# A change to a kernel

A Trainium2 kernel in raw Bass. Each change is traced through the code before it is run; then its result is given, and at the end why.

## The inputs

From the reference program:

~~~python
kernel_name = 'mk_vit_tower_postln_d2_tok_img512_r4_1fc5e0'
~~~

The reference program's inputs, by name, type and shape:

~~~text
x: float32 [32, 3, 96, 96]
L0_tok_W_main: float32 [64, 768]
L0_tok_b_main: float32 [64]
L0_tok_W_sx: float32 [16, 768]
L0_tok_b_sx: float32 [16]
L0_tok_W_sy: float32 [16, 768]
L0_tok_b_sy: float32 [16]
L0_tok_ln_g: float32 [128]
L0_tok_ln_b: float32 [128]
L0_attn_ke_w1: float32 [128, 128]
L0_attn_ke_b1: float32 [128]
L0_attn_ke_w2: float32 [128, 64]
L0_attn_ke_b2: float32 [64]
L0_attn_qe_w1: float32 [128, 128]
L0_attn_qe_b1: float32 [128]
L0_attn_qe_w2: float32 [128, 64]
L0_attn_qe_b2: float32 [64]
L0_attn_amp_w: float32 [128, 64]
L0_attn_amp_b: float32 [64]
L0_attn_v_w: float32 [128, 128]
L0_attn_v_b: float32 [128]
L0_attn_ln_g: float32 [128]
L0_attn_ln_b: float32 [128]
L0_attn_out_w: float32 [128, 128]
L0_attn_out_b: float32 [128]
L0_ffn_gamma: float32 [128]
L0_ffn_beta: float32 [128]
L0_ffn_Wd: float32 [64, 128, 128]
L0_ffn_spline_bases: float32 [64, 128, 16]
L0_ffn_spline_slopes: float32 [64, 128, 16]
L0_ffn_Wu: float32 [64, 128, 128]
L0_ffn_scale: float32 [64]
L1_attn_W_qkvb: float32 [1544, 128]
L1_attn_W_o: float32 [128, 512]
L1_attn_ln_g: float32 [128]
L1_attn_ln_b: float32 [128]
L1_ffn_gate_w: float32 [8, 128]
L1_ffn_w1: float32 [8, 512, 128]
L1_ffn_w2: float32 [8, 128, 512]
L1_ffn_w3: float32 [8, 512, 128]
L1_ffn_sw1: float32 [512, 128]
L1_ffn_sw2: float32 [128, 512]
~~~

## The kernel

This version passes the check below. Parts that the changes do not touch are left out, as marked.

~~~python
from contextlib import ExitStack
import concourse.bass as bass
from concourse import mybir
from concourse.alu_op_type import AluOpType as ALU
F32 = mybir.dt.float32
BF16 = mybir.dt.bfloat16
I32 = mybir.dt.int32
U8 = mybir.dt.uint8
ACT = mybir.ActivationFunctionType
X = mybir.AxisListType.X
D = 128
NIMG, NPATCH = 32, 36
# ... lines 13 to 29 left out
CONST = [("ident", 128), ("maskimg", PI), ("maskU", 32), ("maskS", 128), ("triS", 128), ("triI", 128),
# ... lines 31 to 40 left out
CAT, NCONST = places()
def vit_kernel(nc, A, out, stop=99, dbg=None):
    with ExitStack() as ctx:
# ... lines 44 to 46 left out
        C = {n: cst[:, a:b] for n, (a, b) in CAT.items()}
# ... lines 48 to 61 left out
        gate = sb("gate", [128, E1])
        tokw = sb("tokw", [128, KC * 256])
        sw1, sw2 = tokw[:, 0:INNER], tokw[:, INNER:2 * INNER]
        attw = sb("attw", [128, 7 * 128])
        qkvw = sb("qkvw", [128, 3 * 512 + 8])
        wo = sb("wo", [128, 4 * 128])
        ball = sb("ball", [128, 4 * NI + 2 * (N + 128)])
        B = [ball[:, i * NI:(i + 1) * NI] for i in range(4)]
        B += [ball[:, 4 * NI + i * (N + 128):4 * NI + (i + 1) * (N + 128)] for i in range(2)]
        HA = sb("HA", [128, TI, 128])
        HB = sb("HB", [128, TI, 128])
        stats = sb("stats", [128, TI, 6])
        mv = sb("mv", [128, TI, 2])
        rstd = sb("rstd", [128, TI])
        mhalf = sb("mhalf", [128, TI])
        zb = sb("zb", [128, 512], BF16)
        oneb = sb("oneb", [128, 128], BF16)
        trib = sb("trib", [128, 128], BF16)
        sgT = sb("sgT", [128, N], BF16)
        tsum = sb("tsum", [128, E0])
        csum = sb("csum", [128, 8])
        tsig8 = sb("tsig8", [128, E0], BF16)
        csigb = sb("csigb", [128, E0], BF16)
        key = sb("key", [128, NT, E0])
        kmax = sb("kmax", [128, NT])
        wtop = sb("wtop", [128, NT])
        oh = sb("oh", [128, NT, 2, E0], BF16)
        rk = sb("rk", [128, NT, E0])
        small = sb("small", [128, 16])
        srow = sb("srow", [128, E0])
        pos = sb("pos", [128, NT])
        ohs = sb("ohs", [128, N], BF16)
        k64 = sb("k64", [128, 6, E0])
        offs = sb("offs", [128, E0 + NOV], I32)
        ovx = sb("ovx", [128, NOV], I32)
        hb = sb("hb", [128, 2, 128])
        scl = sb("scl", [128, NT])
        masks = sb("masks", [128, 2, N], U8)
        upper = sb("upper", [128, N], U8)
        B5u = regA[:, 8192:8192 + N + 128]
        picked = regA[:, 0:2 * N].rearrange("p (v n) -> p v n", v=2)
        def per_slot(base, k):
            return base[:, k * 1024:(k + 1) * 1024].rearrange("p (h f) -> p h f", h=NH)
        feat = [regA[:, a:a + 4096].rearrange("p (v h f) -> p v h f", v=2, h=16) for a in (0, 4096)]
        vals = regA[:, 8192:8704].rearrange("p (h e) -> p h e", h=NH)
        outs = regA[:, 8704:9216].rearrange("p (h e) -> p h e", h=NH)
        featT = regW[:, 0:4096].rearrange("p (h v f) -> p h v f", h=NH, v=2)
        xT = regW[:, 4096:4096 + N]
        inverse_T = [regW[:, a:a + 4096] for a in (5248, 9344)]
        relus = regW[:, 13440:13440 + 16 * 130].rearrange("p (h f) -> p h f", h=16)
        scores = regW[:, 16032:16288].rearrange("p (h t) -> p h t", h=NH)
        smm = [per_slot(ball, k) for k in range(6)]
        scaled_mask = [ball[:, a:a + 256].rearrange("p (h t) -> p h t", h=NH) for a in (6656, 6912)]
        homes = [attw[:, 0:512], tokw[:, 1024:1536], sgT[:, 0:1024].bitcast(F32), ohs[:, 0:1024].bitcast(F32),
                 regW[:, 15520:16032], ball[:, 6144:6656]]
        rhs_v = [t.rearrange("p (h e) -> p h e", h=NH) for t in homes]
        gk4, lower = sb("gk4", [128, NH * 128]), sb("lower", [128, NH * 128])
        ov_wd, ov_wu = gk4, lower
        lower3 = lower.rearrange("p (t s) -> p t s", s=32)
        term = k64.rearrange("p a b -> p (a b)")
        delta = rk.rearrange("p a b -> p (a b)")[:, 0:NH * 65].rearrange("p (h e) -> p h e", h=NH)
        outT = key.rearrange("p a b -> p (a b)")[:, 0:512]
        sums9 = sb("sums9", [128, NT, 16])
        junk = sb("junk", [128, 4, 2, 128], BF16)
        hscs = sb("hscs", [128, NT, 6, NH])
        beta = sb("beta", [128, NT, NH])
        gs = regA[:, 0:4 * N]
        sg = regA[:, 4608:5632].rearrange("p (u i) -> p u i", u=2)
        gg = regA[:, 5632:6656].rearrange("p (u i) -> p u i", u=2)
        ov1 = regW[:, 13312:16384].rearrange("p (u w i) -> p u w i", u=2, w=3)
        sh_early = regA[:, 7808:7808 + 6 * 128]
        h3T = regA[:, 6656:6656 + N]
        yrows = B[4][:, 0:N].rearrange("p (t d) -> p t d", d=128)
        unperm = [regW[:, k * N:(k + 1) * N] for k in range(3)] + [regW[:, 5760 + k * N:5760 + (k + 1) * N] for k in range(2)]
        unperm += [B[i][:, 0:N] for i in (1, 2, 0, 5)]
        ps = ctx.enter_context(nc.psum_tensor("ps", [128, 4096], F32))
        def bank(b, n=512, p=128):
            return ps[0:p, b * 512:b * 512 + n]
        S = {}
        def sems(*names):
            for n in names:
                S[n] = ctx.enter_context(nc.semaphore(n))
        sems("in_const", "in_tok", "in_patches0", "in_patches1", "in_patches2", "in_wd", "in_wu", "in_att", "in_tab", "in_qkv", "in_ffn", "in_ffn2", "stored")
        sems("dve_step", "act_step", "pool_step", "consts_made", "pads_zero", "var_ready", "rstd_ready")
        sems("tok_ps", "tok_own", "tok_used", "h0_ready", "job_ps", "job_act", "job_dve", "z_abs", "ln_ready", "phase_abs", "phase_held", "sines", "kq_ready",
             "retr_ready", "h1_ready", "h1b_ready", "z1_ready", "dve_h1b", "tab_rest", "y_final", "sgT_ready", "sig_ready", "key_ps", "key_used")
        sems("oh_ready", "rank_ps", "cnt_ready", "start_ps", "route_cols", "rows_ps", "pair_cols", "late_ps", "slots_ready", "pairs_ps", "pairs_ready",
             "perm_made", "perm_used", "unperm_made", "unsort_ps", "unsort_used", "tile_var", "tile_rstd", "hb_ready", "twice_ready", "sorted_ps", "sorted_ready", "win_ps", "upper_ps", "win_copied", "upper_copied", "upper_ready", "merged", "u_ready", "cell_ready", "first_cells", "cells_free", "ov0_ready", "yT_ps",
             "accs_copied", "hn_ready", "posrow_ready")
        sems("tab_split", "tab_high", "tab_low", "tab_ps", "tab_used", "mask_ready", "mask_used", "hs_ready", "h2_ready", "h2T_ready", "rows_used")
        sems("qk_ps", "v_ps", "relu_done", "vb_done", "prod_done", "ft_ps", "ft_done", "gram_ps", "beta_ps", "beta_done", "xT_ps", "xT_done",
             "sums_step", "hsc_done", "hm_done", "gk_done", "sc_done", "smm_done", "diag_zero", "inv_done", "e_ps", "delta_done",
             "o_ps", "o_done", "ot_ps", "ot_done", "y_ps", "y_done", "l1_step", "rv_done")
        sems("h3_ready", "h3T_ready", "gate_ps", "s1_ps", "s1_used", "sh_ps", "sh_early_ps", "sh_early_done", "sh_added", "up_ps", "silu_done", "up_used", "g_done",
             "y1_ps", "y1_copied", "ov_up_ready", "ov_down_ready", "ffn_wd_used", "h3T_ps", "top_ready", "wtop_exp", "es_copied")
        block = ctx.enter_context(nc.Block())
        count = {}
        HG = E0 // 2 // GRP
        LG = NOV // GRP
        def window_starts(eng, a, n):
            return nc.values_load_multi_w_load_instructions(
                offs[0:1, a:a + n], engines=[eng.engine], min_val=0, max_val=N,
                skip_runtime_bounds_check_because="slots, from counts of the N tokens, or N for the padding")[1]
        def late_weights(eng, a, n, top):
            return nc.values_load_multi_w_load_instructions(
                ovx[0:1, a:a + n], engines=[eng.engine], min_val=0, max_val=top,
                skip_runtime_bounds_check_because="an expert's number times its width, zero for unused windows")[1]
        def post(ins, name):
            ins.then_inc(S[name], 1)
            count[name] = count.get(name, 0) + 1
        def done(eng, ins, name):
            post(ins, name)
            eng.wait_ge(S[name], count[name])
        JOBS = [("tokT", 0, "act"), ("tokT", 1, "act"), ("h0T", 0, "act"), ("w1k", 0, "act"), ("w1q", 0, "act"), ("tokT", 2, "act"),
                ("amp", 0, "dve"), ("v", 0, "dve"), ("h0T", 1, "act"), ("w1k", 1, "act"), ("w1q", 1, "act"), ("amp", 1, "dve"),
                ("v", 1, "dve"), ("h0T", 2, "act"), ("w1k", 2, "act"), ("w1q", 2, "act"), ("amp", 2, "dve"), ("v", 2, "dve")]
        JOBS += [("w2k", g, "act") for g in range(3)] + [("w2q", g, "act") for g in range(3)]
        JOBS += [("score", 0, "dve"), ("retr", 0, "dve"), ("score", 1, "dve"), ("retr", 1, "dve"), ("rnT", 0, "act"), ("att", 0, "dve"),
                 ("score", 2, "dve"), ("retr", 2, "dve"), ("rnT", 1, "act"), ("att", 1, "dve"), ("rnT", 2, "act"), ("att", 2, "dve")]
        JOBS += [(what, g, "act") for what in ("h1T", "h1B", "z1T") for g in range(3)]
        JOB = {(what, g): n for n, (what, g, _) in enumerate(JOBS)}
        def wait_used(eng, n):
            mine = JOBS[n][2]
            eng.wait_ge(S["job_" + mine], sum(j[2] == mine for j in JOBS[:n + 1]))
        def wait_full(eng, what, g):
            n = JOB[what, g]
            eng.wait_ge(S["job_ps"], n + 1)
            return job_bank(n)
        def job_bank(n):
            return ((n + 6) % 8) * 512
        QK_BANK, V_BANK, G_BANK = 5, 7, 2
        FT_BANK = [3, 4]
        E_BANK, O_BANK, OT_BANK, Y_BANK = 0, (1, 0), 1, 0
        GROUPS = [(0, 3), (3, 6), (6, 9)]
        LAG = 5
        SLOTS = NT + LAG
        GROUP = [g for g, (a, b) in enumerate(GROUPS) for _ in range(a, b)]
        STEPS = {3: ((1, 8), (8, 16)), 4: ((16, 23), (23, 31)), 6: ((1, 8), (8, 16)), 7: ((16, 23), (23, 31)),
                 9: ((1, 8), (8, 16)), 10: ((16, 23), (23, 31))}
        FIRST6 = ((0, 6), (6, 9))
        SHARED = [(i, *cg) for i, cg in enumerate([(c, g) for c in range(4) for g in range(2)] + [(c, 2) for c in range(4)])]
        UNSORT_BANK = [2, 5]
        XT_BANK = [0, 1, 0]
        def shared_bank(n):
            return (5 if n < 8 else 6) + n % 2
        def upto(eng, name, n):
            if n > 0:
                eng.wait_ge(S[name], n)
        @block.sync
        def _(sp):
            def load(dst, src, name):
                sp.dma_start(dst, src).then_inc(S[name], 16)
            load(tokw[:], A["tokw"], "in_tok")
            for g, (a, b) in enumerate(TILES4):
                load(patches[:, :, a * PI:b * PI], A["patches"][:, :, a * PI:b * PI], f"in_patches{g}")
                if g == 0:
                    load(rows[:], A["rows"].partition_broadcast(128), "in_const")
                    load(cst[:], A["consts"], "in_const")
                    load(cols[:], A["cols"], "in_const")
                    load(scale_row[:], A["scale"].partition_broadcast(128), "in_const")
            load(attw[:], A["attw"], "in_att")
            load(wd, A["wd"], "in_wd")
            load(wu, A["wu"], "in_wu")
            load(qkvw[:], A["qkvw"], "in_qkv")
            load(wo[:], A["wo"], "in_qkv")
            load(gate[:], A["gate"], "in_qkv")
            sp.wait_ge(S["tok_ps"], 6)
# ... lines 229 to 238 left out
            if stop < 5:
                for n, v in (("in_wd", 16), ("in_wu", 16), ("in_att", 16), ("in_tab", 32), ("in_qkv", 48)):
                    sp.wait_ge(S[n], v)
            if stop == 1:
                sp.wait_ge(S["h0_ready"], 3)
                sp.dma_start(dbg[0:PI, :], HA[0:PI, :, :].rearrange("p a b -> p (a b)")).then_inc(S["stored"], 16)
            elif stop == 2:
                wait_used(sp, JOB["h1B", 2])
                sp.dma_start(dbg[:, 0:N], HB[:, 0:NT, :].rearrange("p a b -> p (a b)")).then_inc(S["stored"], 16)
            elif stop == 3:
                sp.wait_ge(S["h2_ready"], NT)
                sp.dma_start(dbg[:, 0:N], HA[:, 0:NT, :].rearrange("p a b -> p (a b)")).then_inc(S["stored"], 16)
            elif stop == 4:
                sp.wait_ge(S["h3_ready"], NT)
                sp.dma_start(dbg[:, 0:N], HB[:, 0:NT, :].rearrange("p a b -> p (a b)")).then_inc(S["stored"], 16)
            else:
                sp.wait_ge(S["y_final"], NT)
                sp.dma_start(out, HA[:, 0:NT, :]).then_inc(S["stored"], 16)
            sp.wait_ge(S["stored"], 16)
        @block.tensor
        def _(pe):
            I = C["ident"]
            def tokenize(g, far):
                a, b = TILES4[g]
                w = (b - a) * PI
                for k in range(KC):
                    last = nc.tensor.matmul(ps[:, (2 * g + far) * 512:(2 * g + far) * 512 + w],
                                            tokw[:, k * 256 + far * 128:k * 256 + far * 128 + 128],
                                            patches[:, k, a * PI:b * PI], start=(k == 0), stop=(k == KC - 1))
                post(last, "tok_ps")
            def job(what, g):
                n = JOB[what, g]
                assert n == count.get("job_ps", 0)
                if n >= 8:
                    wait_used(pe, n - 8)
                elif n >= 6:
                    pe.wait_ge(S["tok_used"], 3)
                elif n >= 2:
                    pe.wait_ge(S["tok_used"], 2)
                return job_bank(n)
            def tiles_T(what, g, src, p, groups, w):
                a, b = groups[g]
                o = job(what, g)
                for t in range(a, b):
                    last = nc.tensor.transpose(ps[:, o + (t - a) * w:o + (t - a) * w + w], src[0:p, t, :], I[0:p, 0:p])
                post(last, "job_ps")
            def columns(what, g, w, src):
                a, b = TILES4[g]
                o = job(what, g)
                post(nc.tensor.matmul(ps[:, o:o + (b - a) * PI], w, src[:, a * PI:b * PI], start=True, stop=True), "job_ps")
            def rows_of(what, g, left, right):
                a, b = TILES4[g]
                o = job(what, g)
                for t in range(a, b):
                    r = right(t)
                    w = r.shape[-1]
                    last = nc.tensor.matmul(ps[0:PI, o + (t - a) * w:o + (t - a + 1) * w], left(t), r, start=True, stop=True)
                post(last, "job_ps")
            def tile_of(buf, p=128):
                return lambda t: buf[0:p, t * PI:(t + 1) * PI]
            def att_w(i):
                return attw[:, i * 128:(i + 1) * 128]
            def tokens_back(g):
                pe.wait_ge(S["tok_used"], g + 1)
                if g == 0:
                    pe.wait_ge(S["in_const"], 64)
                a, b = TILES4[g]
                o = job("tokT", g)
                for t in range(a, b):
                    last = nc.tensor.transpose(ps[0:PI, o + (t - a) * 128:o + (t - a) * 128 + 128],
                                               B[1][:, t * PI:(t + 1) * PI], I)
                post(last, "job_ps")
            def first_layers(g):
                pe.wait_ge(S["h0_ready"], g + 1)
                if g == 0:
                    pe.wait_ge(S["in_att"], 16)
                tiles_T("h0T", g, HA, PI, TILES4, PI)
                wait_used(pe, JOB["h0T", g])
                columns("w1k", g, att_w(0), B[0])
                columns("w1q", g, att_w(1), B[0])
# ... lines 319 to 324 stand in the diff
                tokenize(g, 0)
                if g == 1:
                    tokens_back(0)
                tokenize(g, 1)
            tokens_back(1)
            if stop == 1:
                tokens_back(2)
                return
            first_layers(0)
            tokens_back(2)
            amplitudes_values(0)
            first_layers(1)
            amplitudes_values(1)
            first_layers(2)
            amplitudes_values(2)
            for g in range(3):
                wait_used(pe, JOB["w1k", g])
                columns("w2k", g, att_w(2), B[1])
            for g in range(3):
                wait_used(pe, JOB["w1q", g])
                columns("w2q", g, att_w(3), B[2])
            def score(g):
                pe.wait_ge(S["kq_ready"], g + 1)
                rows_of("score", g, tile_of(B[3]), tile_of(B[4]))
            def retrieve(g):
                wait_used(pe, JOB["score", g])
                wait_used(pe, JOB["v", g])
                rows_of("retr", g, tile_of(B[5], PI), lambda t: HB[0:PI, t, :])
            def out_layer(g):
                pe.wait_ge(S["retr_ready"], g + 1)
                tiles_T("rnT", g, HB, PI, TILES4, PI)
                wait_used(pe, JOB["rnT", g])
                rows_of("att", g, tile_of(B[1]), lambda t: att_w(6))
            score(0)
            retrieve(0)
            score(1)
            retrieve(1)
            out_layer(0)
            score(2)
            retrieve(2)
            out_layer(1)
            out_layer(2)
            for g in range(3):
                pe.wait_ge(S["h1_ready"], g + 1)
                tiles_T("h1T", g, HA, PI, TILES4, PI)
            wait_used(pe, JOB["h1T", 2])
            for g in range(3):
                tiles_T("h1B", g, B[0][:, 0:N].rearrange("p (t n) -> p t n", n=128), 128, TILES9, 128)
            if stop == 2:
                return
            for g in range(3):
                pe.wait_ge(S["z1_ready"], g + 1)
                tiles_T("z1T", g, HA, 128, TILES9, 128)
            pe.wait_ge(S["sig_ready"], 1)
            wait_used(pe, JOB["z1T", 2])
            for t in range(NT):
                for i, w in enumerate((tsig8, csigb)):
                    last = nc.tensor.matmul(ps[:, t * E0:(t + 1) * E0], sgT[:, t * 128:(t + 1) * 128], w[:],
                                            start=(i == 0), stop=(i == 1))
            post(last, "key_ps")
            def position_rows(o):
                for j in range(NT):
                    last = nc.tensor.matmul(ps[:, o + j * 128:o + (j + 1) * 128], pos[:, j:j + 1].to_broadcast([128, 128]),
                                            I, start=True, stop=True)
                post(last, "rows_ps")
            def route_and_sort(E, r, dup, src, meanwhile=lambda n: None):
                pe.wait_ge(S["oh_ready"], r + 1)
                for j in range(NT):
                    for i in range(j + 1):
                        nc.tensor.matmul(ps[:, j * E:(j + 1) * E], trib[:] if i == j else oneb[:], oh[:, i, 0, 0:E],
                                         start=(i == 0), stop=(i == j))
                M = dup * E
                for i in range(NT):
                    last = nc.tensor.matmul(ps[0:M, 1024:1025], oh[:, i, 0:dup, 0:E], oneb[:, 0:1],
                                            start=(i == 0), stop=(i == NT - 1))
                post(last, "rank_ps")
                pe.wait_ge(S["cnt_ready"], r + 1)
                cnt = small[0:E, 0:1]
                tri = C["triS"][0:E, 0:E]
                for d in range(dup):
# ... lines 405 to 407 left out
                for j in range(NT):
                    if j == 3:
# ... lines 410 to 412 left out
                        nc.tensor.matmul(ps[0:NOV, o:o + E], late.to_broadcast([E, NOV]), C["triI"][0:E, 0:E], start=True, stop=True)
# ... lines 414 to 472 left out
            pe.wait_ge(S["pads_zero"], 1)
# ... lines 474 to 598 left out
            def shared_up(count_):
                for _ in range(count_):
# ... lines 601 to 724 left out
        def _(act):
# ... lines 726 to 761 left out
            post(nc.scalar.activation(B[0][:], B[0][:], ACT.Ln, bias=C["one"]), "ln_ready")
# ... lines 763 to 769 left out
            for a, b in TILES4:
                for i in range(2):
                    v = B[3 + i][:, a * PI:b * PI]
                    post(nc.scalar.activation(v, v, ACT.Sin, bias=C["sin_bias"], scale=C["sin_scale"]), "sines")
# ... lines 774 to 828 left out
            for g in range(1, GRID):
                if g >= 3:
                    act.wait_ge(S["tab_used"], 3 * (g - 2))
                post(nc.scalar.activation(masks[:, g % 2, :], B[1][:, 0:N], ACT.Relu, bias=C["from_cell"][:, g:g + 1]), "mask_ready")
# ... lines 833 to 880 left out
            def shared_up(n):
                _, c, g = SHARED[n]
# ... lines 883 to 958 left out
        def _(pool):
            done(pool, nc.gpsimd.memset(mhalf[:], -0.5), "pool_step")
            nc.gpsimd.memset(zb[:], 0.0).then_inc(S["consts_made"], 1)
            nc.gpsimd.memset(oneb[:], 1.0).then_inc(S["consts_made"], 1)
            def inv_sqrt(p, a, b):
                n = count.get("rstd_ready", 0) + 1
                pool.wait_ge(S["var_ready"], n)
                post(nc.gpsimd.tensor_tensor(rstd[0:p, a:b], rstd[0:p, a:b], mhalf[0:p, a:b], ALU.pow), "rstd_ready")
            nc.gpsimd.memset(B[4][:, NI:], 0.0).then_inc(S["pads_zero"], 1)
# ... lines 968 to 982 left out
            post(nc.gpsimd.tensor_tensor(tab_lo, tab, tab_lo, ALU.subtract), "tab_split")
            pool.wait_ge(S["in_wd"], 16)
            pool.wait_ge(S["in_wu"], 16)
            pool.wait_ge(S["pairs_ready"], 1)
            at = late_weights(pool, 0, NOV, (E0 - 1) * 128)
            for w, dst in ((wd, ov_wd), (wu, ov_wu)):
                for i in range(NOV):
                    last = nc.gpsimd.tensor_copy(dst[:, i * 128:(i + 1) * 128], w[:, bass.ds(at[i], 128)])
                post(last, "ov0_ready")
            def tile_inv_sqrt(n, i):
                pool.wait_ge(S["tile_var"], n)
                post(nc.gpsimd.tensor_tensor(rstd[:, i:i + 1], rstd[:, i:i + 1], mhalf[:, 0:1], ALU.pow), "tile_rstd")
            def unsort(n0):
                for i in range(NT):
                    tile_inv_sqrt(n0 + i + 1, i)
            unsort(0)
            if stop == 3:
                return
            def decay_mask(j):
                pool.wait_ge(S["hsc_done"], j + 1)
                upto(pool, "gk_done", j - 1)
                if j == 0:
                    pool.wait_ge(S["unsort_ps"], NT)
                nc.gpsimd.tensor_tensor(scaled_mask[j % 2], C["maskU"].unsqueeze(1).to_broadcast([128, NH, 32]),
                                        hscs[:, j, 2, :].unsqueeze(2).to_broadcast([128, NH, 32]), ALU.mult).then_inc(S["hm_done"], 1)
            def scaled_values(j):
                pool.wait_ge(S["sums_step"], 4 * j + 4)
                pool.wait_ge(S["vb_done"], j + 1)
                upto(pool, "e_ps", j - 5)
                nc.gpsimd.tensor_tensor(rhs_v[j % 6], vals, sums9[:, j, 8:16].unsqueeze(2).to_broadcast([128, NH, 64]),
                                        ALU.mult).then_inc(S["rv_done"], 1)
            def score_mask(j):
                pool.wait_ge(S["sc_done"], j + 1)
                upto(pool, "o_ps", 2 * (j - 5))
                nc.gpsimd.tensor_tensor(smm[j % 6].rearrange("p h (b t) -> p h b t", b=4),
                                        scores.unsqueeze(2).to_broadcast([128, NH, 4, 32]),
                                        C["maskS"].rearrange("p (b t) -> p b t", b=4).unsqueeze(1).to_broadcast([128, NH, 4, 32]),
                                        ALU.mult).then_inc(S["smm_done"], 1)
            def clear_inverse(k):
                o = k % 4 * 1024
                nc.gpsimd.memset(inverse_T[k // 4][:, o:o + 1024], 0.0).then_inc(S["diag_zero"], 1)
            for j in range(SLOTS + 1):
                b = j - LAG
                if b >= 1:
                    tile_inv_sqrt(NT + 2 * b - 1, b - 1)
                if 1 <= j <= NT:
                    score_mask(j - 1)
                if b >= 1:
                    tile_inv_sqrt(NT + 2 * b, b - 1)
                if j < NT:
                    decay_mask(j)
                    scaled_values(j)
                if j < 4:
                    clear_inverse(2 * j)
                    clear_inverse(2 * j + 1)
                if 0 <= b < NT:
                    nc.gpsimd.tensor_tensor(hb[:, b % 2, :], HA[:, b, :], R["l1_b"], ALU.add).then_inc(S["hb_ready"], 1)
            if stop > 4:
                pool.wait_ge(S["sh_early_done"], 1)
                pool.wait_ge(S["perm_used"], 2 * NT)
                post(nc.gpsimd.tensor_tensor(HB[:, 0:6, :], HB[:, 0:6, :], sh_early.rearrange("p (t d) -> p t d", d=128), ALU.add),
                     "sh_added")
                unsort(3 * NT)
        @block.vector
        def _(dve):
            def step(ins):
                done(dve, ins, "dve_step")
            def norm(src, dst, p, a, b):
                for i in range(a, b):
                    last = nc.vector.bn_stats(stats[0:p, i, :], src[0:p, i, :])
                step(last)
                for i in range(a, b):
                    last = nc.vector.bn_aggr(mv[0:p, i, :], stats[0:p, i, :])
                step(last)
                post(nc.vector.tensor_scalar(rstd[0:p, a:b], mv[0:p, a:b, 1], EPS, None, ALU.add), "var_ready")
                dve.wait_ge(S["rstd_ready"], count["var_ready"])
                for i in range(a, b):
                    last = nc.vector.tensor_scalar(dst[0:p, i, :], src[0:p, i, :], mv[0:p, i, 0:1], rstd[0:p, i:i + 1],
                                                   ALU.subtract, ALU.mult)
                return last
            def over_tiles(row, p, t):
                return row[0:p, :].unsqueeze(1).to_broadcast([p, t, 128])
            dve.wait_ge(S["in_const"], 64)
            nc.vector.tensor_copy(trib[:], C["triS"]).then_inc(S["consts_made"], 1)
            def shifted_channels(g):
                a, b = TILES4[g]
                dve.wait_ge(S["tok_own"], g + 1)
                own = B[1][:, a * PI:b * PI]
                far = ps[:, (2 * g + 1) * 512:(2 * g + 1) * 512 + (b - a) * PI]
                for q in range(4):
                    p = slice(32 * q, 32 * q + 16)
                    if q < 2:
                        x, y = own[p].rearrange("p (m j) -> p m j", j=6), far[p].rearrange("p (m j) -> p m j", j=6)
                    else:
                        x, y = own[p].rearrange("p (b i) -> p b i", i=36), far[p].rearrange("p (b i) -> p b i", i=36)
                    s1 = 1 if q < 2 else 6
                    if q % 2 == 0:
                        x, y = x[:, :, :-s1], y[:, :, s1:]
                    else:
                        x, y = x[:, :, s1:], y[:, :, :-s1]
                    last = nc.vector.tensor_tensor(x, y, x, ALU.add)
                post(last, "tok_used")
            def token_norm(g):
                a, b = TILES4[g]
                wait_used(dve, JOB["tokT", g])
                step(norm(HA, HA, PI, a, b))
                h = HA[0:PI, a:b, :]
                step(nc.vector.tensor_tensor(h, h, over_tiles(R["tok_g"], PI, b - a), ALU.mult))
                post(nc.vector.tensor_tensor(h, h, over_tiles(R["tok_b"], PI, b - a), ALU.add), "h0_ready")
            def amplitudes_values(g):
                a, b = TILES4[g]
                o = wait_full(dve, "amp", g)
                post(nc.vector.tensor_scalar(B[5][:, a * PI:b * PI], ps[:, o:o + (b - a) * PI], Cc["amp_b"], None, ALU.add), "job_dve")
                o = wait_full(dve, "v", g)
                post(nc.vector.tensor_tensor(HB[0:PI, a:b, :], ps[0:PI, o:o + (b - a) * 128].rearrange("p (t d) -> p t d", d=128),
                                             over_tiles(R["v_b"], PI, b - a), ALU.add), "job_dve")
            shifted_channels(0)
            token_norm(0)
            shifted_channels(1)
            token_norm(1)
            shifted_channels(2)
            token_norm(2)
            if stop == 1:
                dve.wait_ge(S["h0_ready"], 3)
                return
            for g in range(3):
                amplitudes_values(g)
            dve.wait_ge(S["in_wd"], 16)
            step(nc.vector.tensor_reduce(tsum[:], wd.rearrange("p (t h) -> p t h", h=128), X, ALU.add))
            def sign(dst, src, tmp, times):
                step(nc.vector.tensor_scalar(tmp, src, 0.0, times, ALU.is_gt, ALU.mult))
                step(nc.vector.tensor_scalar(src, src, 0.0, times, ALU.is_lt, ALU.mult))
                step(nc.vector.tensor_tensor(dst, tmp, src, ALU.subtract))
            sign(tsig8[:], tsum[:], srow[:], 8.0)
            step(nc.vector.tensor_reduce(csum[:], tsig8[:].rearrange("p (c j) -> p c j", j=8), X, ALU.add))
            sign(small[:, 8:16], csum[:], small[:, 0:8], 8.0 * 4096.0)
            done(dve, nc.vector.tensor_copy(csigb[:].rearrange("p (c j) -> p c j", j=8), small[:, 8:16].unsqueeze(2).to_broadcast([128, 8, 8])), "sig_ready")
            dve.wait_ge(S["ln_ready"], 1)
            step(nc.vector.scalar_tensor_tensor(B[0][:], B[5][:, 0:NI], 0.0, B[0][:], ALU.max, ALU.add))
            for i in range(2):
                wait_used(dve, JOB["w2q" if i else "w2k", 2])
                held = B[3 + i][64:128, 0:NI]
                post(nc.vector.tensor_scalar(held, held, BELOW1, -BELOW1, ALU.min, ALU.max), "phase_held")
            def keys_queries(g):
                a, b = TILES4[g]
                c = slice(a * PI, b * PI)
                for i in range(2):
                    dve.wait_ge(S["sines"], 2 * g + i + 1)
                    last = nc.vector.scalar_tensor_tensor(B[3 + i][:, c], B[0][:, c], 0.1, B[3 + i][:, c], ALU.add, ALU.mult)
                post(last, "kq_ready")
            def retrieval(g):
                a, b = TILES4[g]
                o = wait_full(dve, "score", g)
                post(nc.vector.tensor_tensor(B[5][0:PI, a * PI:b * PI].rearrange("p (t l) -> p t l", l=PI),
                                             ps[0:PI, o:o + (b - a) * PI].rearrange("p (t l) -> p t l", l=PI),
                                             C["maskimg"][0:PI, :].unsqueeze(1).to_broadcast([PI, b - a, PI]), ALU.mult), "job_dve")
                o = wait_full(dve, "retr", g)
                post(nc.vector.tensor_scalar(HB[0:PI, a:b, :], ps[0:PI, o:o + (b - a) * 128].rearrange("p (t d) -> p t d", d=128),
                                             C["invnorm"][0:PI, :], None, ALU.mult), "job_dve")
                wait_used(dve, JOB["retr", g])
                post(norm(HB, HB, PI, a, b), "retr_ready")
            def attention_out(g):
                a, b = TILES4[g]
                h = HA[0:PI, a:b, :]
                o = wait_full(dve, "att", g)
                post(nc.vector.scalar_tensor_tensor(h, h, 2.0, ps[0:PI, o:o + (b - a) * 128].rearrange("p (t d) -> p t d", d=128),
                                                    ALU.mult, ALU.add), "job_dve")
# ... lines 1150 to 1168 left out
            step(nc.vector.tensor_tensor(key[:], ps[:, 0:NT * E0].rearrange("p (t e) -> p t e", e=E0),
                                         C["keybias"].unsqueeze(1).to_broadcast([128, NT, E0]), ALU.add))
# ... lines 1171 to 1175 left out
            def perm_to(r, a, b):
                for j in range(a, b):
# ... lines 1178 to 1180 left out
                    post(nc.vector.tensor_scalar(B[1 + j % 2][:, 0:N], C["slot"], pos[:, j:j + 1], None, ALU.is_equal), "perm_made")
            def route(E, r, dup, weight):
# ... lines 1183 to 1194 left out
                step(nc.vector.tensor_scalar(k64[0:E, 0, 0:8], C["tile_end"][0:E, :], small[0:E, 0:1], None, ALU.is_lt, ALU.add,
# ... lines 1196 to 1200 left out
                kc = C["kcol"][0:NOV, :]
# ... lines 1202 to 1205 left out
                step(nc.vector.scalar_tensor_tensor(k64[0:NOV, 1, 0:E], ps[0:NOV, o + 128:o + 128 + E], C["k128"][0:NOV, :], in_k,
                                                    ALU.subtract, ALU.mult, accum_out=small[0:NOV, 11:12]))
                step(nc.vector.scalar_tensor_tensor(k64[0:NOV, 2, 0:E], C["expert1"][0:NOV, 0:E], 1.0, in_k, ALU.mult, ALU.mult,
# ... lines 1209 to 1218 left out
                if r == 0:
                    step(nc.vector.tensor_scalar(ohs[0:M, :], C["slot"][0:M, :], small[0:M, 1:2], None, ALU.is_ge))
                    done(dve, nc.vector.scalar_tensor_tensor(ohs[0:M, :], C["slot"][0:M, :], small[0:M, 2:3], ohs[0:M, :],
                                                             ALU.is_lt, ALU.mult), "slots_ready")
            def make_unperm(r):
                dve.wait_ge(S["posrow_ready"], r + 1)
                for s_ in range(NT):
                    if s_ == NT - 1:
                        dve.wait_ge(S["yT_ps"], r + 1)
                    post(nc.vector.tensor_scalar(unperm[s_], B[3][:, 0:N], C["slotcol"][:, s_:s_ + 1], None, ALU.is_equal), "unperm_made")
# ... lines 1229 to 1256 left out
            step(nc.vector.tensor_scalar(upper[:], C["slot"], srow[:, E0 // 2:E0 // 2 + 1], None, ALU.is_ge))
# ... lines 1258 to 1382 left out
            for j in range(SLOTS + 1):
# ... lines 1384 to 1402 left out
                if j in STEPS:
                    solve_rows(*STEPS[j][1])
                    if STEPS[j][1][1] == 31:
                        from_lanes(max(g for g, (_, e) in enumerate(GROUPS) if e <= j))
# ... lines 1407 to 1416 left out
            step(nc.vector.tensor_tensor(lg, lg, C["prefer"].unsqueeze(1).to_broadcast([128, NT, E1]), ALU.mult))
# ... lines 1418 to 1441 left out
def pack(a):
# ... lines 1443 to 1466 left out
    bm, bx, by = (a[n].reshape(-1, 16) for n in ("L0_tok_b_main", "L0_tok_b_sx", "L0_tok_b_sy"))
# ... lines 1468 to 1498 left out
    c["triS"] = i < j
# ... lines 1500 to 1514 left out
    o["consts"] = np.concatenate([np.asarray(c[n], f) for n, _ in CONST], axis=1)
# ... lines 1516 to 1527 left out
~~~

## The check

Each version is built for the chip and then run in the instruction-level simulator with its race detector on. The run must end, and the outputs must be finite and agree with the reference within bounds. A version can fail by a data race, a semaphore race, a deadlock, NaN or inf, wrong values, a read of memory that it has not written, or a refusal by the build. The simulator fills memory that was never written with NaN and refuses most reads of bytes that still belong to an earlier tile.

## Change 1, to the kernel above

~~~diff
--- before.py
+++ after.py
@@ -319,6 +319,9 @@
             def amplitudes_values(g):
                 columns("amp", g, att_w(4), B[0])
                 rows_of("v", g, tile_of(B[0]), lambda t: att_w(5))
+            pe.wait_ge(S["consts_made"], 2)
+            for _ in range(16):
+                nc.tensor.matmul(ps[:, 3584:4096], oneb[:], zb[:], start=True, stop=True)
             pe.wait_ge(S["in_tok"], 16)
             for g in range(3):
                 pe.wait_ge(S[f"in_patches{g}"], 16)
~~~

### Trace

1. The single hunk sits in the tensor block, after `amplitudes_values` is defined and before `pe.wait_ge(S["in_tok"], 16)`. It adds `pe.wait_ge(S["consts_made"], 2)` and sixteen matmuls, each with stationary `oneb[:]`, moving `zb[:]`, output `ps[:, 3584:4096]`, and `start=True, stop=True`. No new buffer or semaphore appears, and no increment is attached.

2. Operands. `oneb` is [128, 128] BF16 and `zb` is [128, 512] BF16, both in SBUF. The output is 128 x 512 fp32. Columns 3584 to 4095 are 512 * 4 = 2048 bytes starting at 3584 / 512 = bank 7, so the output is exactly one bank. The two inputs share a dtype and a contraction of 128. The Trainium skill's PSUM page allows one matmul output of up to one bank, so each matmul is legal.

3. Does the output disturb other users of bank 7? `tokenize(g, far)` writes bank 2g + far, so g = 0, 1, 2 covers banks 0 to 5. `job_bank(n)` is ((n + 6) % 8) * 512: job 0 goes to bank 6 and job 1 (`tokT`, 1) to bank 7. Job 1 is issued by the same tensor queue much later, and the TensorE page states that matmuls start and complete in program order. Job 1's reader needs `job_ps` at 2, which is incremented after the dummy matmuls. No printed ScalarE or VectorE access to bank 7 comes before that. The later transposes overwrite what the dummies left. This closes.

4. Accumulation. All sixteen carry `start=True`, so each overwrites its bank and no partial sum is open at that time. The values are 1 * 0 summed, finite zeros. `tokenize` groups stand in other banks, outside the zero region. Nothing numeric follows from the dummies.

5. Who writes `oneb` and `zb`? The pool block has `done(pool, nc.gpsimd.memset(mhalf[:], -0.5), "pool_step")`, then `nc.gpsimd.memset(zb[:], 0.0).then_inc(S["consts_made"], 1)`, then `nc.gpsimd.memset(oneb[:], 1.0).then_inc(S["consts_made"], 1)`. If only these counted, the value 2 would mean both tiles are written.

6. Who else increments `consts_made`? The vector block has `dve.wait_ge(S["in_const"], 64)` and then `nc.vector.tensor_copy(trib[:], C["triS"]).then_inc(S["consts_made"], 1)`. So three increments reach the semaphore, from two engines, and its final value is 3. The new wait asks for 2.

7. Which pairs can meet the wait?
   - `zb` + `oneb`: both operands are ready, `trib` follows later.
   - `zb` + `trib`: the count is 2 while the `oneb` memset may still be running, and the matmuls read unfinished `oneb`.
   - `trib` cannot contribute twice, so `zb` plus one other is the only family if the pool order holds.

8. Is the `trib` increment held behind anything that excludes the second pair? It needs `in_const` at 64, four loads on the sync queue issued after `tokw` and `patches` group 0. Those loads have no printed wait on the pool engine or on the tensor engine before them; the sync block's first printed wait is `sp.wait_ge(S["tok_ps"], 6)`, after all four of them. The vector block waits for no pool result before the copy. Thus no semaphore chain orders `trib`'s increment after `oneb`'s, nor after the new wait.

9. Would time settle it? The loads are long and the memsets short, so the usual run meets 2 with the pool pair and the numbers come out right. That is timing, not an order: the skill's overview calls the engines independent processors that synchronize only through semaphores. A detector that checks ordering sees a wait for 2 with a third increment that is concurrent with it.

10. Does a later wait repair it? Any wait for `consts_made` in omitted lines stands elsewhere; a wait for 3 further down would be satisfied by every increment, but could not order the earlier reads of `oneb`. A wait between the threshold and the matmuls is not present in the hunk.

11. Deadlock check. The pool reaches both memsets after its own `pool_step`, with no tensor dependence, so the value 2 always arrives. Sixteen matmuls delay `tokenize` only briefly. No cycle is formed.

12. Weighing. Bank 7, legality, values and progress all close. The mixed-engine count stays open: a wait at 2 of 3, with pool and vector increments unordered. It exists on every schedule as an ambiguity, while the stale read of `oneb` itself is only possible. The forecast is a report of a semaphore race at the new wait on `consts_made`, ahead of any data race on `oneb`.

Verdict before the run: it fails with a semaphore race (chance of passing: 17 in 100).

### Result

The version failed with a semaphore race.

~~~text
SemaphoreRace: DVE (I-6409) increments semaphore 116:consts_made from 2 to 3 and is not ordered after PE (I-82)'s wait for it >= 2, which can be met by Pool (I-6088) (incremented it to 1), Pool (I-6089) (incremented it to 2) and also by Pool (I-6088) (incremented it to 1) and this update: on hardware the wait may pass after either.
~~~

## Trying a fix

Steps 7 to 9 found it: DVE (I-6409), the `trib` copy, is unordered with Pool (I-6088) and Pool (I-6089), so PE (I-82) may count it towards 2. A repair must order that increment after both Pool ones; raising the threshold to 3 would tie the warm-up to `in_const`.

~~~diff
--- before.py
+++ after.py
@@ -1067,4 +1067,5 @@
                 return row[0:p, :].unsqueeze(1).to_broadcast([p, t, 128])
             dve.wait_ge(S["in_const"], 64)
+            dve.wait_ge(S["consts_made"], 2)
             nc.vector.tensor_copy(trib[:], C["triS"]).then_inc(S["consts_made"], 1)
             def shifted_channels(g):
~~~

Only the two Pool memsets can meet the new vector wait, so `trib`'s increment follows both increments that the tensor wait counts, and 2 now proves `zb` and `oneb` written. The total stays 3 for any left-out wait. Pool reaches both memsets without needing the vector engine, so no cycle forms. What remains is a left-out access to bank 7 that the race could have hidden; the printed job order makes that unlikely. Chance of passing: 93 in 100.

The patched version passed the check.

The run confirms that ordering the `trib` copy after both memsets removes the reported race and that nothing hidden behind it fails the check; the patched version was not run on a chip. The patch cures the fault and keeps the whole change. It gives up the copy's freedom to run before the memsets end, though the copy reads neither tile. The new wait could equally stand before `dve.wait_ge(S["in_const"], 64)`. The text before the patch says that a repair must order the increment after both Pool ones, which is too strict: ordering it after the tensor wait, or moving it to a semaphore of its own and adjusting any left-out wait that counts it, would also remove this race.

## Why change 1 failed

The rule behind the message is that an increment that a wait did not count, and that could help meet it in place of one that it counted, must be ordered after that wait, or after the increments that it counted. The message names the first order; the patch supplies the second. Before the change the same three increments reached the semaphore, but this early wait for part of them did not exist.

On a chip the wait really could pass early. The dummy products would then come from unfinished `oneb`, but they land in bank 7, which no printed line reads before job 1 overwrites it on the in-order tensor queue. Harm to the outputs is therefore not visible in the printed code (not run).

The trace in hindsight. The forecast was right. Steps 6 to 8 decided it, and they hold. Step 10 left a later wait in omitted lines open; the patched version keeps the total at 3 and passes, so the runs do not show what such a wait asks for. The time estimate in step 9 was a guess, though the run did take the Pool pair first. The possible stale read of `oneb` named in step 12 is absent from the patched version, where the count of 2 needs both memsets.

To carry over. When a change adds a wait on an existing shared semaphore, list every increment of it from every engine and check that only one set can reach the threshold, and that any further increment that could help meet the wait in place of a counted one is ordered after the wait or after the increments that the wait counts.
